# A change to a kernel

A Trainium2 kernel in Tile for eight cores. Each change is traced through the code before it is run; then its result is given, and at the end why.

## The inputs

From the reference program:

~~~python
kernel_name = 'mk_recurrent_d1_jaxref_r8_4fe92c'
~~~

The reference program's inputs, by name, type and shape, before any split over the cores:

~~~text
L0_attn_x: bfloat16 [8, 512, 128]
L0_attn_uv_w: bfloat16 [128, 256]
L0_attn_o_w: bfloat16 [128, 128]
L0_attn_rpe_pos_w: bfloat16 [1, 32]
L0_attn_rpe_ln_w: bfloat16 [3, 32]
L0_attn_rpe_ln_b: bfloat16 [3, 32]
L0_attn_rpe_fc_w: bfloat16 [3, 32, 32]
L0_attn_rpe_out_ln_w: bfloat16 [32]
L0_attn_rpe_out_ln_b: bfloat16 [32]
L0_attn_rpe_out_w: bfloat16 [32, 128]
L0_ffn_W1: bfloat16 [8, 128, 512]
L0_ffn_b1: bfloat16 [8, 512]
L0_ffn_W2: bfloat16 [8, 512, 128]
L0_ffn_b2: bfloat16 [8, 128]
L0_ffn_Wr: bfloat16 [128, 8]
L0_ffn_br: bfloat16 [8]
L0_ffn_gamma: bfloat16 [128]
L0_ffn_beta: bfloat16 [128]
~~~

## The kernel

This version passes the check below. Lines that stand in the diff are not repeated here, as marked.

~~~python
import ml_dtypes
import numpy as np
import concourse.bass as bass
from concourse import mybir
from concourse.libnrt import PhysicalAddress
from concourse.replica_groups import get_dma_mask_from_physical, logical_to_physical_core_id
F32 = mybir.dt.float32
BF = mybir.dt.bfloat16
U32 = mybir.dt.uint32
AF = mybir.ActivationFunctionType
# ... lines 11 to 18 stand in the diff
def _tables():
    idx = (4 * np.arange(128)[None, :] + np.arange(4)[:, None]).reshape(-1)
    k = idx.astype(np.float64) + 0.5
    def cs(rows):
        ang = 2 * np.pi * np.outer(rows, k) / 1024.0
        t = np.stack([np.cos(ang), np.sin(ang)], 1)
        t = t.reshape(4, 128, 2, 512).transpose(1, 0, 2, 3)
# ... lines 26 to 300 stand in the diff
                base = arm.logical - arm.logical % 8
                rank = arm.logical % 8
                phys = [logical_to_physical_core_id(base + r, arm.node_id_4, trn_type="TRN2") for r in range(8)]
                masks = [get_dma_mask_from_physical(p, phys[0]) for p in phys]
# ... lines 305 to 313 stand in the diff
~~~

## The check

Each version is built for the chip and then run in the instruction-level simulator with its race detector on. The run must end, and the outputs must be finite and agree with the reference within bounds. A version can fail by a data race, a semaphore race, a deadlock, NaN or inf, wrong values, a read of memory that it has not written, or a refusal by the build. The simulator fills memory that was never written with NaN and refuses most reads of bytes that still belong to an earlier tile. Tile gives a tile its slot at its first write; tiles of one tag take their slots in the order in which the code first writes them, while other ready work may be reordered; a deadlock over slots is found when the kernel is built.

## Change 1, to the kernel above

~~~diff
--- before.py
+++ after.py
@@ -11,8 +11,6 @@
 ALU = mybir.AluOpType
 AX = mybir.AxisListType
 ET = mybir.EngineType
-N = 512
-D = 128
 EPS = 1e-5
 def input_shard_spec():
     return {"L0_attn_x": (("core_a", "core_b", "hbm"), None, None)}
@@ -26,275 +24,380 @@
         return np.ascontiguousarray(t).astype(ml_dtypes.bfloat16)
     half = cs(idx + 0.5)
     whole = cs(idx.astype(np.float64))
+    whole = np.ascontiguousarray(whole.reshape(128, 4, 2, 2, 256).transpose(3, 0, 1, 2, 4))
     q = np.arange(128)
-    tab = np.zeros((8, 128, 2), np.float32)
+    pack = np.zeros((128, 64 + 24 + 8), np.float32)
+    pack[:, :64] = np.eye(128).astype(ml_dtypes.bfloat16).view(np.float32)
     for r in range(8):
         p = 4 * q + r // 2
         pos = p if r % 2 == 0 else -(p + 1)
-        tab[r, :, 0] = pos
-        tab[r, :, 1] = np.where(np.abs(pos) < 512, 0.99 ** np.abs(pos) / 512.0, 0.0)
-    return half, whole, tab
+        pack[:, 64 + 3 * r] = pos
+        pack[:, 65 + 3 * r] = pos.astype(np.float64) ** 2
+        pack[:, 66 + 3 * r] = np.where(np.abs(pos) < 512, 0.99 ** np.abs(pos) / 1024.0, 0.0)
+    pack[:, 88:96] = np.arange(8)[None, :]
+    return half, whole, pack
 def kernel(tc, ins, outs):
     nc = tc.nc
     out = outs[0]
-    half_np, whole_np, tab_np = _tables()
+    half_np, whole_np, pack_np = _tables()
     half_d = nc.inline_tensor(half_np, name="dft_half")
     whole_d = nc.inline_tensor(whole_np, name="dft_whole")
-    tab_d = nc.inline_tensor(tab_np, name="pos_tab")
-    ident_d = nc.inline_tensor(np.eye(128).astype(ml_dtypes.bfloat16), name="ident_tab")
+    pack_d = nc.inline_tensor(pack_np, name="const_pack")
     x = ins["L0_attn_x"]
     nosync = mybir.DependencyInfo(mybir.DependencyClass.NoSync, mybir.DependencyReason.DATA)
+    V, A, G, T, S = nc.vector, nc.scalar, nc.gpsimd, nc.tensor, nc.sync
     class Chain:
         def __init__(self):
             self.last = None
         def mm(self, *a, **k):
-            i = nc.tensor.matmul(*a, **k)
+            i = T.matmul(*a, **k)
             if self.last is not None:
                 tc.add_manual_dep(i.ins, self.last.ins.name, nosync, reason="bank order")
             self.last = i
             return i
-    with tc.sbuf_pool(name="sb", bufs=1) as sb, tc.psum_pool(name="ps", bufs=1) as ps:
-        xt = sb.tile([128, 4, D], BF, name="xt")
-        nc.sync.dma_start(out=xt[:], in_=x[0].rearrange("(p c) d -> p c d", p=128))
-        pid = nc.sync.partition_id()
-        tab = sb.tile([128, 2], F32, name="tab")
-        nc.sync.dma_start(out=tab[:], in_=tab_d[bass.ds(pid, 1), :, :].rearrange("r p t -> p (r t)"))
-        wrow = sb.tile([128, 32], BF, name="wrow")
-        nc.scalar.dma_start(out=wrow[:], in_=ins["L0_attn_rpe_pos_w"][:, :].to_broadcast([128, 32]))
-        lnp = sb.tile([32, 8], BF, name="lnp")
+    with (
+        tc.sbuf_pool(name="sb", bufs=1) as sb,
+        tc.psum_pool(name="ps", bufs=1) as ps,
+        tc.manual_schedule(engines={ET.PE, ET.Activation, ET.DVE, ET.Pool, ET.SP}),
+    ):
+        def st_(shape, dt, name):
+            return sb.tile(shape, dt, name=name)
+        def pt(shape, dt, name, tag):
+            return ps.tile(shape, dt, name=name, tag=tag)
+        xt = st_([128, 4, 128], BF, "xt")
+        S.dma_start(out=xt[:], in_=x[0].rearrange("(p c) d -> p c d", p=128))
+        pack = st_([128, 96], F32, "pack")
+        S.dma_start(out=pack[:], in_=pack_d[:, :])
+        wrow = st_([128, 32], BF, "wrow")
+        S.dma_start(out=wrow[:], in_=ins["L0_attn_rpe_pos_w"][:, :].to_broadcast([128, 32]))
+        wr = st_([128, 8], BF, "wr")
+        S.dma_start(out=wr[:], in_=ins["L0_ffn_Wr"][:, :])
+        uvw = st_([128, 256], BF, "uvw")
+        S.dma_start(out=uvw[:], in_=ins["L0_attn_uv_w"][:, :])
+        whole = [st_([128, 4, 2, 256], BF, f"whole{i}") for i in range(2)]
+        half = st_([128, 4, 2, 512], BF, "half")
+        for i in range(2):
+            S.dma_start(out=whole[i][:], in_=whole_d[i])
+        b1all = st_([128, 8, 4], BF, "b1all")
+        S.dma_start(out=b1all[:], in_=ins["L0_ffn_b1"][:, :].rearrange("e (p c) -> p e c", c=4))
+        S.dma_start(out=half[:, 0:2], in_=half_d[:, 0:2])
+        S.dma_start(out=half[:, 2:4], in_=half_d[:, 2:4])
+        fcw = st_([32, 3, 32], BF, "fcw")
+        A.dma_start(out=fcw[:], in_=ins["L0_attn_rpe_fc_w"][:, :, :].rearrange("l f g -> f l g"))
+        roww = st_([32, 128], BF, "roww")
+        A.dma_start(out=roww[:], in_=ins["L0_attn_rpe_out_w"][:, :])
+        A.preload_act_table(AF.Sqrt)
+        zero_row = st_([128, 512], BF, "zero_row")
+        G.memset(zero_row[:], 0.0)
+        lnp = st_([32, 8], BF, "lnp")
         with nc.allow_non_contiguous_dma(reason="small"):
-            nc.scalar.dma_start(out=lnp[:, 0:3], in_=ins["L0_attn_rpe_ln_w"][:, :].rearrange("l f -> f l"))
-            nc.scalar.dma_start(out=lnp[:, 4:7], in_=ins["L0_attn_rpe_ln_b"][:, :].rearrange("l f -> f l"))
-            nc.scalar.dma_start(out=lnp[:, 3:4], in_=ins["L0_attn_rpe_out_ln_w"][:].rearrange("(f o) -> f o", o=1))
-            nc.scalar.dma_start(out=lnp[:, 7:8], in_=ins["L0_attn_rpe_out_ln_b"][:].rearrange("(f o) -> f o", o=1))
-        fcw = sb.tile([32, 3, 32], BF, name="fcw")
-        nc.scalar.dma_start(out=fcw[:], in_=ins["L0_attn_rpe_fc_w"][:, :, :].rearrange("l f g -> f l g"))
-        roww = sb.tile([32, D], BF, name="roww")
-        nc.scalar.dma_start(out=roww[:], in_=ins["L0_attn_rpe_out_w"][:, :])
-        ident = sb.tile([128, 128], BF, name="ident")
-        nc.sync.dma_start(out=ident[:], in_=ident_d[:, :])
-        uvw = sb.tile([128, 256], BF, name="uvw")
-        nc.sync.dma_start(out=uvw[:], in_=ins["L0_attn_uv_w"][:, :])
-        wr = sb.tile([128, 8], BF, name="wr")
-        nc.sync.dma_start(out=wr[:], in_=ins["L0_ffn_Wr"][:, :])
-        br = sb.tile([128, 8], BF, name="br")
-        nc.sync.dma_start(out=br[:], in_=ins["L0_ffn_br"][:].rearrange("(o e) -> o e", o=1).to_broadcast([128, 8]))
-        ow = sb.tile([128, 128], BF, name="ow")
-        nc.sync.dma_start(out=ow[:], in_=ins["L0_attn_o_w"][:, :])
-        whole = sb.tile([128, 4, 2, 512], BF, name="whole")
-        half = sb.tile([128, 4, 2, 512], BF, name="half")
-        for c in range(4):
-            nc.sync.dma_start(out=whole[:, c], in_=whole_d[:, c])
-        for c in range(4):
-            nc.sync.dma_start(out=half[:, c], in_=half_d[:, c])
-        gam = sb.tile([128, 128], BF, name="gam")
-        bet = sb.tile([128, 128], BF, name="bet")
-        nc.sync.dma_start(out=gam[:], in_=ins["L0_ffn_gamma"][:].rearrange("(o e) -> o e", o=1).to_broadcast([128, 128]))
-        nc.sync.dma_start(out=bet[:], in_=ins["L0_ffn_beta"][:].rearrange("(o e) -> o e", o=1).to_broadcast([128, 128]))
-        mhalf = sb.tile([128, 8], F32, name="mhalf")
-        nc.gpsimd.memset(mhalf[:], -0.5)
-        ebase = sb.tile([128, 8], F32, name="ebase")
-        nc.gpsimd.memset(ebase[:], float(np.e))
-        ones_bf = sb.tile([128, 128], BF, name="ones_bf")
-        nc.gpsimd.memset(ones_bf[:], 1.0)
-        ones_row = sb.tile([1, 512], BF, name="ones_row")
-        nc.gpsimd.memset(ones_row[:], 1.0)
-        zero_row = sb.tile([1, 512], BF, name="zero_row")
-        nc.gpsimd.memset(zero_row[:], 0.0)
-        lnf = sb.tile([32, 8], F32, name="lnf")
-        nc.vector.tensor_copy(lnf[:], lnp[:])
-        wrf = sb.tile([128, 8], F32, name="wrf")
-        nc.vector.tensor_scalar(wrf[:], wr[:], 1.0 / 512.0, None, ALU.mult)
-        def rstd_of(dst, var, n, name):
-            ve = sb.tile([128, n], F32, name=name + "_ve")
-            nc.gpsimd.tensor_scalar(ve[:], var, EPS, None, ALU.add)
-            nc.gpsimd.tensor_tensor(dst, ve[:], mhalf[:, 0:n], ALU.pow)
-        st = sb.tile([128, 4, 6], F32, name="st")
-        mv = sb.tile([128, 4, 2], F32, name="mv")
-        for c in range(4):
-            nc.vector.bn_stats(st[:, c], xt[:, c])
-            nc.vector.bn_aggr(mv[:, c], st[:, c])
-        rn = sb.tile([128, 2, 4], F32, name="rn")
-        rstd_of(rn[:, 0], mv[:, :, 1], 4, "lnx")
-        nc.vector.scalar_tensor_tensor(rn[:, 1], mv[:, :, 0], -1.0, rn[:, 0], ALU.mult, ALU.mult)
-        xn = sb.tile([128, 4, D], BF, name="xn")
-        for c in range(4):
-            nc.vector.tensor_scalar(xn[:, c], xt[:, c], rn[:, 0, c : c + 1], rn[:, 1, c : c + 1], ALU.mult, ALU.add)
-        xnT_ps = ps.tile([128, 4, 128], BF, name="xnT_ps", tag="b1")
-        for c in range(4):
-            nc.tensor.transpose(xnT_ps[:, c], xn[:, c], ident[:])
-        xnT = sb.tile([128, 4, 128], BF, name="xnT")
-        nc.vector.tensor_copy(xnT[:], xnT_ps[:])
+            G.dma_start(out=lnp[:, 0:3], in_=ins["L0_attn_rpe_ln_w"][:, :].rearrange("l f -> f l"))
+            G.dma_start(out=lnp[:, 4:7], in_=ins["L0_attn_rpe_ln_b"][:, :].rearrange("l f -> f l"))
+            G.dma_start(out=lnp[:, 3:4], in_=ins["L0_attn_rpe_out_ln_w"][:].rearrange("(f o) -> f o", o=1))
+            G.dma_start(out=lnp[:, 7:8], in_=ins["L0_attn_rpe_out_ln_b"][:].rearrange("(f o) -> f o", o=1))
+        br = st_([1, 8], BF, "br")
+        G.dma_start(out=br[:], in_=ins["L0_ffn_br"][:].rearrange("(o e) -> o e", o=1))
+        mhalf = st_([128, 4], F32, "mhalf")
+        G.memset(mhalf[:], -0.5)
+        eps = st_([128, 1], F32, "eps")
+        V.memset(eps[:], EPS)
+        ones_bf = st_([128, 128], BF, "ones_bf")
+        V.memset(ones_bf[:], 1.0)
+        pid = V.partition_id()
+        ident = pack[:, 0:64].bitcast(BF)
+        iota8 = pack[:, 88:96]
+        wu = pt([128, 512], F32, "wu", "b5")
+        for _ in range(9):
+            T.matmul(wu[:], lhsT=zero_row[:, 0:128], rhs=zero_row[:], start=True, stop=True)
+        st = st_([128, 4, 6], F32, "st")
+        mv = st_([128, 4, 2], F32, "mv")
+        for c in range(4):
+            V.bn_stats(st[:, c], xt[:, c])
+        for c in range(4):
+            V.bn_aggr(mv[:, c], st[:, c])
+        sd = st_([128, 4], F32, "sd")
+        A.activation(sd[:], mv[:, :, 1], AF.Sqrt, bias=eps[:, 0:1])
+        A.preload_act_table(AF.Silu)
+        tab = st_([128, 3], F32, "tab")
+        V.tensor_copy(tab[:], pack[:, bass.ds(pid * 3 + 64, 3)])
+        wst = st_([128, 6], F32, "wst")
+        wmv = st_([128, 2], F32, "wmv")
+        V.bn_stats(wst[:], wrow[:])
+        V.bn_aggr(wmv[:], wst[:])
+        rr = [st_([128, 1], F32, f"rr{i}") for i in range(4)]
+        ve = [st_([128, 1], F32, f"ve{i}") for i in range(4)]
+        V.tensor_scalar(ve[0][:], tab[:, 1:2], wmv[:, 1:2], EPS, ALU.mult, ALU.add)
+        G.tensor_tensor(rr[0][:], ve[0][:], mhalf[:, 0:1], ALU.pow)
+        rn = st_([128, 2, 4], F32, "rn")
+        V.reciprocal(rn[:, 0], sd[:])
+        V.scalar_tensor_tensor(rn[:, 1], mv[:, :, 0], -1.0, rn[:, 0], ALU.mult, ALU.mult)
+        hl = st_([128, 2, 8], BF, "hl")
+        rn_f = rn[:].rearrange("p a c -> p (a c)")
+        V.tensor_copy(hl[:, 0], rn_f)
+        V.tensor_sub(hl[:, 1], rn_f, hl[:, 0])
+        m_ps = pt([128, 1], F32, "m_ps", "b7")
+        ch = Chain()
+        k = 0
+        for z in range(2):
+            for c in range(4):
+                ch.mm(m_ps[:], lhsT=xt[:, c], rhs=hl[:, z, c : c + 1], start=(k == 0), stop=False)
+                ch.mm(m_ps[:], lhsT=ones_bf[:], rhs=hl[:, z, 4 + c : 5 + c], start=False, stop=(k == 7))
+                k += 1
+        xn = st_([128, 4, 128], BF, "xn")
+        wrf = st_([128, 8], F32, "wrf")
+        V.tensor_scalar(wrf[:], wr[:], 1.0 / 512.0, None, ALU.mult)
+        V.tensor_scalar(xn[:, 0], xt[:, 0], rn[:, 0, 0:1], rn[:, 1, 0:1], ALU.mult, ALU.add)
+        wc = st_([128, 32], F32, "wc")
+        hn = [st_([128, 32], BF, f"hn{i}") for i in range(4)]
+        V.tensor_scalar(wc[:], wrow[:], wmv[:, 0:1], tab[:, 0:1], ALU.subtract, ALU.mult)
+        V.tensor_scalar(hn[0][:], wc[:], rr[0][:, 0:1], None, ALU.mult)
+        mb = st_([128, 1], F32, "mb")
+        V.tensor_copy(mb[:], m_ps[:])
+        lg_ps = pt([128, 8], F32, "lg_ps", "b7")
+        cl = Chain()
+        cl.mm(lg_ps[:], lhsT=mb[:].to_broadcast([128, 128]), rhs=wrf[:], start=True, stop=False)
+        cl.mm(lg_ps[:], lhsT=ones_bf[0:1, :], rhs=br[:], start=False, stop=True)
+        xnT_ps = pt([128, 4, 128], BF, "xnT_ps", "b1")
+        T.transpose(xnT_ps[:, 0], xn[:, 0], ident)
+        hT = [pt([32, 128], BF, f"hT{i}", "b0") for i in range(1)]
+        T.transpose(hT[0][:], hn[0][:], ident)
+        for c in range(1, 4):
+            V.tensor_scalar(xn[:, c], xt[:, c], rn[:, 0, c : c + 1], rn[:, 1, c : c + 1], ALU.mult, ALU.add)
+            T.transpose(xnT_ps[:, c], xn[:, c], ident)
+        lnf = st_([32, 8], F32, "lnf")
+        V.tensor_copy(lnf[:], lnp[:])
+        lnh = st_([32, 8], F32, "lnh")
+        a = [st_([32, 128], BF, f"a{i}") for i in range(4)]
+        A.activation(a[0][:], hT[0][:], AF.Silu, scale=lnf[:, 0:1], bias=lnf[:, 4:5])
+        lg = st_([128, 8], F32, "lg")
+        V.tensor_copy(lg[:], lg_ps[:])
+        ls = st_([128, 8], F32, "ls")
+        V.max(ls[:], lg[:])
+        ix = st_([128, 8], U32, "ix")
+        V.max_index(ix[:], ls[:], lg[:])
+        xnT = st_([128, 4, 128], BF, "xnT")
         xnT_f = xnT[:].rearrange("d c t -> d (c t)")
-        hl = sb.tile([128, 2, 8], BF, name="hl")
-        rn_f = rn[:].rearrange("p a c -> p (a c)")
-        nc.vector.tensor_copy(hl[:, 0], rn_f)
-        nc.vector.tensor_sub(hl[:, 1], rn_f, hl[:, 0])
-        m_ps = ps.tile([128, 1], F32, name="m_ps", tag="b7")
-        ch = Chain()
-        first = True
-        for c in range(4):
-            for z in range(2):
-                ch.mm(m_ps[:], lhsT=xt[:, c], rhs=hl[:, z, c : c + 1], start=first, stop=False)
-                first = False
-                ch.mm(m_ps[:], lhsT=ones_bf[:], rhs=hl[:, z, 4 + c : 5 + c], start=False, stop=(c == 3 and z == 1))
-        mb = sb.tile([128, 128], F32, name="mb")
-        nc.vector.tensor_copy(mb[:], m_ps[:].to_broadcast([128, 128]))
-        lg_ps = ps.tile([128, 8], F32, name="lg_ps", tag="b7")
-        nc.tensor.matmul(lg_ps[:], lhsT=mb[:], rhs=wrf[:], start=True, stop=True)
-        lg = sb.tile([128, 8], F32, name="lg")
-        nc.vector.tensor_add(lg[:], lg_ps[:], br[:])
-        ls = sb.tile([128, 8], F32, name="ls")
-        nc.vector.max(ls[:], lg[:])
-        ix = sb.tile([128, 8], U32, name="ix")
-        nc.vector.max_index(ix[:], ls[:], lg[:])
-        w1 = [sb.tile([128, 512], BF, name=f"w1_{k}") for k in range(2)]
-        w2 = [sb.tile([128, 4, 128], BF, name=f"w2_{k}") for k in range(2)]
-        b1 = [sb.tile([1, 512], BF, name=f"b1_{k}") for k in range(2)]
-        b2 = [sb.tile([1, 128], BF, name=f"b2_{k}") for k in range(2)]
+        V.tensor_copy(xnT[:], xnT_ps[:])
+        w1 = [st_([128, 512], BF, f"w1_{k}") for k in range(2)]
+        w2 = [st_([128, 4, 128], BF, f"w2_{k}") for k in range(2)]
+        b2 = [st_([1, 128], BF, f"b2_{k}") for k in range(2)]
+        ev = []
         for k in range(2):
-            e = nc.sync.value_load(ix[0:1, k : k + 1], min_val=0, max_val=7)
-            nc.sync.dma_start(out=w1[k][:], in_=ins["L0_ffn_W1"][bass.ds(e, 1), :, :].rearrange("e d f -> (e d) f"))
-            nc.sync.dma_start(out=b1[k][:], in_=ins["L0_ffn_b1"][bass.ds(e, 1), :])
-            nc.sync.dma_start(out=w2[k][:], in_=ins["L0_ffn_W2"][bass.ds(e, 1), :, :].rearrange("e (p c) d -> (e p) c d", p=128))
-            nc.sync.dma_start(out=b2[k][:], in_=ins["L0_ffn_b2"][bass.ds(e, 1), :])
-        dl = sb.tile([128, 8], F32, name="dl")
-        nc.vector.tensor_scalar(dl[:], ls[:], ls[:, 0:1], None, ALU.subtract)
-        ex = sb.tile([128, 8], F32, name="ex")
-        nc.gpsimd.tensor_tensor(ex[:], ebase[:], dl[:], ALU.pow)
-        zs = sb.tile([128, 1], F32, name="zs")
-        nc.vector.reduce_sum(zs[:], ex[:], axis=AX.X)
-        rz = sb.tile([128, 1], F32, name="rz")
-        nc.vector.reciprocal(rz[:], zs[:])
-        dd = sb.tile([128, 1], F32, name="dd")
-        nc.vector.tensor_scalar(dd[:], ex[:, 1:2], ex[:, 0:1], rz[:, 0:1], ALU.subtract, ALU.mult)
-        th = sb.tile([128, 1], F32, name="th")
-        nc.scalar.activation(th[:], dd[:], AF.Tanh, scale=0.5)
-        tw = sb.tile([128, 2], F32, name="tw")
-        nc.vector.tensor_scalar(tw[:, 0:1], th[:], -0.5, 0.5, ALU.mult, ALU.add)
-        nc.vector.tensor_scalar(tw[:, 1:2], th[:], 0.5, 0.5, ALU.mult, ALU.add)
-        u_ps = ps.tile([128, 512], F32, name="u_ps", tag="b2")
-        nc.tensor.matmul(u_ps[:], lhsT=uvw[:, 0:128], rhs=xnT_f, start=True, stop=True)
-        uT = sb.tile([128, 512], BF, name="uT")
-        v_ps = ps.tile([128, 4, 128], F32, name="v_ps", tag="b1")
-        for c in range(4):
-            nc.tensor.matmul(v_ps[:, c], lhsT=xnT[:, c], rhs=uvw[:, 128:256], start=True, stop=True)
-        v = sb.tile([128, 4, 128], BF, name="v")
-        nc.scalar.activation(v[:], v_ps[:], AF.Silu)
-        nc.scalar.activation(uT[:], u_ps[:], AF.Silu)
-        hcur = sb.tile([128, 32], F32, name="h0")
-        nc.vector.tensor_scalar(hcur[:], wrow[:], tab[:, 0:1], None, ALU.mult)
-        hsrc = hcur
-        tt_ps = None
-        for i in range(4):
-            rst = sb.tile([128, 6], F32, name=f"rst{i}")
-            rmv = sb.tile([128, 2], F32, name=f"rmv{i}")
-            nc.vector.bn_stats(rst[:], hsrc[:])
-            nc.vector.bn_aggr(rmv[:], rst[:])
-            rr = sb.tile([128, 1], F32, name=f"rr{i}")
-            rstd_of(rr[:], rmv[:, 1:2], 1, f"rp{i}")
-            hn = sb.tile([128, 32], BF, name=f"hn{i}")
-            nc.vector.tensor_scalar(hn[:], hsrc[:], rmv[:, 0:1], rr[:, 0:1], ALU.subtract, ALU.mult)
-            hT_ps = ps.tile([32, 128], BF, name=f"hT_ps{i}", tag="b0")
-            nc.tensor.transpose(hT_ps[:], hn[:], ident[:])
-            a = sb.tile([32, 128], BF, name=f"a{i}")
-            nc.scalar.activation(a[:], hT_ps[:], AF.Silu, scale=lnf[:, i : i + 1], bias=lnf[:, 4 + i : 5 + i])
-            if i < 3:
-                hsrc = ps.tile([128, 32], F32, name=f"h_ps{i}", tag="b0")
-                nc.tensor.matmul(hsrc[:], lhsT=a[:], rhs=fcw[:, i], start=True, stop=True)
-            else:
-                tt_ps = ps.tile([128, 128], F32, name="tt_ps", tag="b0")
-                nc.tensor.matmul(tt_ps[:], lhsT=a[:], rhs=roww[:], start=True, stop=True)
-        tmine = sb.tile([128, 128], BF, name="tmine")
-        nc.vector.tensor_scalar(tmine[:], tt_ps[:], tab[:, 1:2], None, ALU.mult)
-        tall = sb.tile([128, 8, 128], BF, name="tall")
+            e = S.value_load(ix[0:1, k : k + 1], min_val=0, max_val=7)
+            ev.append(e)
+            S.dma_start(out=w1[k][:], in_=ins["L0_ffn_W1"][bass.ds(e, 1), :, :].rearrange("e d f -> (e d) f"))
+        for k in range(2):
+            S.dma_start(out=w2[k][:], in_=ins["L0_ffn_W2"][bass.ds(ev[k], 1), :, :].rearrange("e (p c) d -> (e p) c d", p=128))
+        for k in range(2):
+            S.dma_start(out=b2[k][:], in_=ins["L0_ffn_b2"][bass.ds(ev[k], 1), :])
+        ow = st_([128, 128], BF, "ow")
+        S.dma_start(out=ow[:], in_=ins["L0_attn_o_w"][:, :])
+        gam = st_([128, 128], BF, "gam")
+        bet = st_([128, 128], BF, "bet")
+        S.dma_start(out=gam[:], in_=ins["L0_ffn_gamma"][:].rearrange("(o e) -> o e", o=1).to_broadcast([128, 128]))
+        S.dma_start(out=bet[:], in_=ins["L0_ffn_beta"][:].rearrange("(o e) -> o e", o=1).to_broadcast([128, 128]))
+        fs = st_([32, 3], F32, "fs")
+        V.reduce_sum(fs[:], fcw[:], axis=AX.X)
+        fn = st_([32, 3], F32, "fn")
+        V.tensor_scalar(fn[:], fs[:], -1.0 / 32.0, None, ALU.mult)
+        fcc = st_([32, 3, 32], BF, "fcc")
+        V.tensor_scalar(fcc[:, 0], fcw[:, 0], fn[:, 0:1], None, ALU.add)
+        h_cur = pt([128, 32], F32, "h1", "b0")
+        T.matmul(h_cur[:], lhsT=a[0][:], rhs=fcc[:, 0], start=True, stop=True)
+        v_ps = pt([128, 4, 128], F32, "v_ps", "b1")
+        for c in range(4):
+            T.matmul(v_ps[:, c], lhsT=xnT[:, c], rhs=uvw[:, 128:256], start=True, stop=True)
+        u_ps = pt([128, 512], F32, "u_ps", "b2")
+        T.matmul(u_ps[:], lhsT=uvw[:, 0:128], rhs=xnT_f, start=True, stop=True)
+        v = st_([128, 4, 128], BF, "v")
+        uT = st_([128, 512], BF, "uT")
+        A.activation(v[:], v_ps[:], AF.Silu)
+        scr = st_([128, 32], F32, "scr")
+        def rpe_norm(i, h):
+            V.tensor_tensor_reduce(scr[:], h[:], h[:], 1.0 / 32.0, EPS, ALU.mult, ALU.add, ve[i][:])
+            G.tensor_tensor(rr[i][:], ve[i][:], mhalf[:, 0:1], ALU.pow)
+            V.tensor_scalar(hn[i][:], h[:], rr[i][:, 0:1], None, ALU.mult)
+            t = pt([32, 128], BF, f"hT{i}", "b0")
+            T.transpose(t[:], hn[i][:], ident)
+            return t
+        def rpe_silu(i, t):
+            A.activation(a[i][:], t[:], AF.Silu, scale=lnf[:, i : i + 1], bias=lnf[:, 4 + i : 5 + i])
+        def rpe_tanh(i, t):
+            th = st_([32, 128], F32, f"rth{i}")
+            z = st_([32, 128], F32, f"rz{i}")
+            A.activation(th[:], t[:], AF.Tanh, scale=lnh[:, i : i + 1], bias=lnh[:, 4 + i : 5 + i])
+            V.tensor_scalar(z[:], t[:], lnf[:, i : i + 1], lnf[:, 4 + i : 5 + i], ALU.mult, ALU.add)
+            V.scalar_tensor_tensor(a[i][:], th[:], 1.0, z[:], ALU.add, ALU.mult)
+        vp = [pt([128, 2, 2, 128], F32, f"vp{i}", f"b{3 + i}") for i in range(2)]
+        vh = [st_([128, 2, 2, 128], BF, f"vh{i}") for i in range(2)]
+        vs = [st_([128, 2, 2, 128], BF, f"vs{i}") for i in range(2)]
+        def fwd(p, tabf, srcf, i, t, kc):
+            cz = Chain()
+            for c in range(4):
+                cz.mm(p[:, t, kc], lhsT=tabf(c, t, 2 * i + kc), rhs=srcf(t, c), start=(c == 0), stop=(c == 3))
+        def vfwd(i, t, kc):
+            fwd(vp[i], lambda c, t, kk: whole[i][:, c, t, kc * 128 : kc * 128 + 128], lambda t, c: v[:, c], i, t, kc)
+        t1 = rpe_norm(1, h_cur)
+        A.activation(uT[:], u_ps[:], AF.Silu)
+        rpe_silu(1, t1)
+        V.tensor_scalar(fcc[:, 1], fcw[:, 1], fn[:, 1:2], None, ALU.add)
+        V.tensor_scalar(fcc[:, 2], fcw[:, 2], fn[:, 2:3], 0.5, ALU.add, ALU.mult)
+        V.tensor_scalar(lnh[:], lnf[:], 0.5, None, ALU.mult)
+        vfwd(0, 0, 0)
+        vfwd(0, 1, 0)
+        h_cur = pt([128, 32], F32, "h2", "b0")
+        T.matmul(h_cur[:], lhsT=a[1][:], rhs=fcc[:, 1], start=True, stop=True)
+        A.preload_act_table(AF.Gelu)
+        vfwd(0, 0, 1)
+        vfwd(0, 1, 1)
+        nmax = st_([128, 1], F32, "nmax")
+        V.tensor_scalar(nmax[:], ls[:, 0:1], -0.5, None, ALU.mult)
+        rt = st_([128, 8], F32, "rt")
+        A.activation(rt[:], ls[:], AF.Tanh, scale=0.5, bias=nmax[:, 0:1])
+        ixf = st_([128, 2], F32, "ixf")
+        V.tensor_copy(ixf[:], ix[:, 0:2])
+        t2 = rpe_norm(2, h_cur)
+        oh = st_([128, 2, 8], F32, "oh")
+        V.tensor_tensor(oh[:], ixf[:].unsqueeze(2).to_broadcast([128, 2, 8]), iota8.unsqueeze(1).to_broadcast([128, 2, 8]), ALU.is_equal)
+        b1m = st_([128, 2, 4, 8], F32, "b1m")
+        b1s = st_([128, 2, 4], F32, "b1s")
+        b1v = b1all[:].rearrange("p e c -> p c e")
+        for k in range(2):
+            V.tensor_tensor(b1m[:, k], b1v, oh[:, k].unsqueeze(1).to_broadcast([128, 4, 8]), ALU.mult)
+        V.reduce_sum(b1s[:], b1m[:], axis=AX.X)
+        rpe_tanh(2, t2)
+        vfwd(1, 0, 0)
+        vfwd(1, 1, 0)
+        h_cur = pt([128, 32], F32, "h3", "b0")
+        T.matmul(h_cur[:], lhsT=a[2][:], rhs=fcc[:, 2], start=True, stop=True)
+        vfwd(1, 0, 1)
+        vfwd(1, 1, 1)
+        ra = st_([128, 8], F32, "ra")
+        V.tensor_scalar(ra[:], rt[:], -1.0, 1.0, ALU.mult, ALU.add)
+        rq = st_([128, 8], F32, "rq")
+        V.reciprocal(rq[:], ra[:])
+        t3 = rpe_norm(3, h_cur)
+        zs = st_([128, 1], F32, "zs")
+        V.reduce_sum(zs[:], rq[:], axis=AX.X)
+        V.tensor_scalar(zs[:], zs[:], -4.0, None, ALU.add)
+        rz = st_([128, 1], F32, "rz")
+        V.reciprocal(rz[:], zs[:])
+        dd = st_([128, 1], F32, "dd")
+        V.tensor_scalar(dd[:], rq[:, 1:2], -1.0, rz[:, 0:1], ALU.add, ALU.mult)
+        th = st_([128, 1], F32, "th")
+        A.activation(th[:], dd[:], AF.Tanh, scale=0.5)
+        rpe_tanh(3, t3)
+        tw = st_([128, 2], F32, "tw")
+        V.tensor_scalar(tw[:, 0:1], th[:], -0.5, 0.5, ALU.mult, ALU.add)
+        V.tensor_scalar(tw[:, 1:2], th[:], 0.5, 0.5, ALU.mult, ALU.add)
+        g_ps = pt([128, 4, 128], F32, "g_ps", "b7")
+        cy = Chain()
+        cy.mm(g_ps[:].rearrange("p c d -> p (c d)"), lhsT=zero_row[:, 0:128], rhs=zero_row[:], start=True, stop=False)
+        for c in range(4):
+            cy.mm(g_ps[:, c], lhsT=xnT[:, c], rhs=ident, start=False, stop=False)
+        w2s = [st_([128, 4, 128], BF, f"w2s_{k}") for k in range(2)]
+        hs = {}
+        def up(k, f):
+            h_ps = pt([128, 512], F32, f"hp_{k}_{f}", f"b{5 + f % 2}")
+            T.matmul(h_ps[:], lhsT=w1[k][:].rearrange("d (p c) -> d c p", c=4)[:, f], rhs=xnT_f, start=True, stop=True)
+            h = st_([128, 4, 128], BF, f"h_{k}_{f}")
+            A.activation(h[:].rearrange("p c t -> p (c t)"), h_ps[:], AF.Gelu, bias=b1s[:, k, f : f + 1])
+            hs[k, f] = h
+        def down(k, f):
+            for c in range(4):
+                cy.mm(g_ps[:, c], lhsT=hs[k, f][:, c], rhs=w2s[k][:, f], start=False, stop=False)
+        up(0, 0)
+        tt_ps = pt([128, 128], F32, "tt_ps", "b0")
+        T.matmul(tt_ps[:], lhsT=a[3][:], rhs=roww[:], start=True, stop=True)
+        tmine = st_([128, 128], BF, "tmine")
+        V.tensor_scalar(tmine[:], tt_ps[:], tab[:, 2:3], None, ALU.mult)
+        tall = st_([128, 8, 128], BF, "tall")
         with tc.collective(replica_groups=[list(range(8))], shared_outs=[tall[:]], sems=1) as cc:
             inc = cc.remote_dma_broadcast_einops(tall[:], tmine[:], remote_sem=cc.sems[0], repeat="R p f -> S p R f")
             cc.wait_inc(cc.sems[0], inc, acquire=[tall[:]])
+        for i in range(2):
+            V.tensor_copy(vh[i][:], vp[i][:])
+            for t in range(2):
+                V.tensor_copy(vs[i][:, t], vh[i][:, 1 - t])
+        up(0, 1)
+        for k in range(2):
+            V.tensor_scalar(w2s[k][:], w2[k][:], tw[:, k : k + 1], None, ALU.mult)
+        down(0, 0)
+        up(0, 2)
+        down(0, 1)
+        up(0, 3)
+        down(0, 2)
+        up(1, 0)
+        down(0, 3)
+        bt = st_([1, 128], F32, "bt")
+        V.tensor_scalar(bt[:], b2[0][:], tw[0:1, 0:1], None, ALU.mult)
+        bc = st_([1, 128], BF, "bc")
+        V.scalar_tensor_tensor(bc[:], b2[1][:], tw[0:1, 1:2], bt[:], ALU.mult, ALU.add)
+        up(1, 1)
+        cy.mm(g_ps[:], lhsT=ones_bf[0:1, :], rhs=bc[:].unsqueeze(1).to_broadcast([1, 4, 128]), start=False, stop=False)
+        down(1, 0)
+        up(1, 2)
+        down(1, 1)
+        up(1, 3)
+        down(1, 2)
+        for c in range(4):
+            cy.mm(g_ps[:, c], lhsT=hs[1, 3][:, c], rhs=w2s[1][:, 3], start=False, stop=(c == 3))
+        A.preload_act_table(AF.Silu)
         tv = tall[:].rearrange("p (c s) d -> p c s d", s=2)
-        ceo = sb.tile([128, 2, 4, 128], BF, name="ceo")
-        nc.vector.tensor_add(ceo[:, 0], tv[:, :, 0], tv[:, :, 1])
-        nc.vector.tensor_sub(ceo[:, 1], tv[:, :, 0], tv[:, :, 1])
-        def forward(src, tab_, tags, name):
-            res = []
+        ceo = st_([128, 2, 4, 128], BF, "ceo")
+        V.tensor_add(ceo[:, 0], tv[:, :, 0], tv[:, :, 1])
+        V.tensor_sub(ceo[:, 1], tv[:, :, 0], tv[:, :, 1])
+        ap_ = [pt([128, 2, 2, 128], F32, f"ap{i}", f"b{1 + i}") for i in range(2)]
+        ah = [st_([128, 2, 2, 128], BF, f"ah{i}") for i in range(2)]
+        for i in range(2):
             for t in range(2):
-                p = ps.tile([128, 4, 128], F32, name=f"{name}{t}", tag=tags[t])
-                cz = Chain()
-                for kc in range(4):
-                    for c in range(4):
-                        cz.mm(p[:, kc], lhsT=tab_[:, c, t, kc * 128 : kc * 128 + 128], rhs=src(t, c), start=(c == 0), stop=(c == 3))
-                res.append(p)
-            return res
-        vh_ps = forward(lambda t, c: v[:, c], whole, ("b3", "b4"), "vh_ps")
-        vh = [sb.tile([128, 4, 128], BF, name=f"vh{t}") for t in range(2)]
-        nc.vector.tensor_copy(vh[0][:], vh_ps[0][:])
-        nc.scalar.copy(vh[1][:], vh_ps[1][:])
-        ah_ps = forward(lambda t, c: ceo[:, t, c], half, ("b1", "b2"), "ah_ps")
-        ah = [sb.tile([128, 4, 128], BF, name=f"ah{t}") for t in range(2)]
-        nc.vector.tensor_copy(ah[0][:], ah_ps[0][:])
-        nc.scalar.copy(ah[1][:], ah_ps[1][:])
-        pr = [sb.tile([128, 4, 128], BF, name=f"pr{t}") for t in range(4)]
-        nc.vector.tensor_mul(pr[0][:], vh[0][:], ah[0][:])
-        nc.vector.tensor_mul(pr[1][:], vh[1][:], ah[1][:])
-        nc.gpsimd.tensor_mul(pr[2][:], vh[0][:], ah[1][:])
-        nc.vector.tensor_mul(pr[3][:], vh[1][:], ah[0][:])
-        yh = [sb.tile([128, 4, 128], BF, name=f"yh{t}") for t in range(2)]
-        nc.vector.tensor_sub(yh[0][:], pr[0][:], pr[1][:])
-        nc.vector.tensor_add(yh[1][:], pr[2][:], pr[3][:])
-        y_ps = ps.tile([128, 512], F32, name="y_ps", tag="b3")
+                for kc in range(2):
+                    fwd(ap_[i], lambda c, t, kk: half[:, c, t, kk * 128 : kk * 128 + 128], lambda t, c: ceo[:, t, c], i, t, kc)
+            A.copy(ah[i][:], ap_[i][:])
+        gst = st_([128, 4, 6], F32, "gst")
+        gmv = st_([128, 4, 2], F32, "gmv")
+        for c in range(4):
+            V.bn_stats(gst[:, c], g_ps[:, c])
+        for c in range(4):
+            V.bn_aggr(gmv[:, c], gst[:, c])
+        gr = st_([128, 4], F32, "gr")
+        gv = st_([128, 4], F32, "gv")
+        V.tensor_scalar(gv[:], gmv[:, :, 1], EPS, None, ALU.add)
+        G.tensor_tensor(gr[:], gv[:], mhalf[:], ALU.pow)
+        yh = [st_([128, 2, 2, 128], BF, f"yh{i}") for i in range(2)]
+        y_ps = pt([128, 512], F32, "y_ps", "b3")
         cz = Chain()
-        for t in range(2):
-            for c in range(4):
-                cz.mm(y_ps[:], lhsT=yh[t][:, c], rhs=half[:, c, t], start=(t == 0 and c == 0), stop=(t == 1 and c == 3))
-        zT = sb.tile([128, 512], BF, name="zT")
-        nc.vector.tensor_mul(zT[:], y_ps[:], uT[:])
-        s_ps = ps.tile([128, 4, 128], F32, name="s_ps", tag="b4")
-        for c in range(4):
-            nc.tensor.matmul(s_ps[:, c], lhsT=zT[:, c * 128 : c * 128 + 128], rhs=ow[:], start=True, stop=True)
-        g_ps = ps.tile([128, 4, 128], F32, name="g_ps", tag="b7")
-        cy = Chain()
-        cy.mm(g_ps[:].rearrange("p c d -> p (c d)"), lhsT=zero_row[:, 0:128], rhs=zero_row[:], start=True, stop=False)
-        for c in range(4):
-            cy.mm(g_ps[:, c], lhsT=xnT[:, c], rhs=ident[:], start=False, stop=False)
-        for k in range(2):
-            w2s = sb.tile([128, 4, 128], BF, name=f"w2s_{k}")
-            nc.vector.tensor_scalar(w2s[:], w2[k][:], tw[:, k : k + 1], None, ALU.mult)
-            for f in range(4):
-                h_ps = ps.tile([128, 512], F32, name=f"h_ps_{k}_{f}", tag=f"b{5 + f % 2}")
-                hc = Chain()
-                hc.mm(h_ps[:], lhsT=w1[k][:].rearrange("d (p c) -> d c p", c=4)[:, f], rhs=xnT_f, start=True, stop=False)
-                hc.mm(h_ps[:], lhsT=b1[k][:].rearrange("d (p c) -> d c p", c=4)[:, f], rhs=ones_row[:], start=False, stop=True)
-                h = sb.tile([128, 4, 128], BF, name=f"h_{k}_{f}")
-                nc.scalar.activation(h[:].rearrange("p c t -> p (c t)"), h_ps[:], AF.Gelu)
-                for c in range(4):
-                    cy.mm(g_ps[:, c], lhsT=h[:, c], rhs=w2s[:, f], start=False, stop=False)
-        bt = sb.tile([1, 128], F32, name="bt")
-        nc.vector.tensor_scalar(bt[:], b2[0][:], tw[0:1, 0:1], None, ALU.mult)
-        bc = sb.tile([1, 4, 128], BF, name="bc")
-        for c in range(4):
-            nc.vector.scalar_tensor_tensor(bc[:, c], b2[1][:], tw[0:1, 1:2], bt[:], ALU.mult, ALU.add)
-        cy.mm(g_ps[:].rearrange("p c d -> p (c d)"), lhsT=ones_row[:, 0:128], rhs=bc[:].rearrange("p c d -> p (c d)"), start=False, stop=True)
-        gst = sb.tile([128, 4, 6], F32, name="gst")
-        gmv = sb.tile([128, 4, 2], F32, name="gmv")
-        for c in range(4):
-            nc.vector.bn_stats(gst[:, c], g_ps[:, c])
-            nc.vector.bn_aggr(gmv[:, c], gst[:, c])
-        gr = sb.tile([128, 4], F32, name="gr")
-        rstd_of(gr[:], gmv[:, :, 1], 4, "lng")
-        gn = sb.tile([128, 4, 128], BF, name="gn")
-        for c in range(4):
-            nc.vector.tensor_scalar(gn[:, c], g_ps[:, c], gmv[:, c, 0:1], gr[:, c : c + 1], ALU.subtract, ALU.mult)
-        gm = sb.tile([128, 4, 128], BF, name="gm")
-        nc.vector.tensor_mul(gm[:], gn[:], gam[:].unsqueeze(1).to_broadcast([128, 4, 128]))
-        gb = sb.tile([128, 4, 128], BF, name="gb")
-        nc.vector.tensor_add(gb[:], gm[:], bet[:].unsqueeze(1).to_broadcast([128, 4, 128]))
-        gs = sb.tile([128, 4, 128], BF, name="gs")
-        nc.scalar.activation(gs[:], gb[:], AF.Silu)
-        sg = sb.tile([128, 4, 128], F32, name="sg")
-        nc.vector.tensor_mul(sg[:], s_ps[:], gs[:])
-        o = sb.tile([128, 4, 128], BF, name="o")
-        nc.vector.tensor_add(o[:], sg[:], xt[:])
-        oall = sb.tile([128, 8, 512], BF, name="oall")
+        for i in range(2):
+            P = st_([128, 2, 2, 128], BF, f"P{i}")
+            Q = st_([128, 2, 2, 128], BF, f"Q{i}")
+            V.tensor_mul(P[:], vh[i][:], ah[i][:])
+            V.tensor_mul(Q[:], vs[i][:], ah[i][:])
+            V.tensor_sub(yh[i][:, 0], P[:, 0], P[:, 1])
+            V.tensor_add(yh[i][:, 1], Q[:, 0], Q[:, 1])
+            for kc in range(2):
+                for t in range(2):
+                    cz.mm(y_ps[:], lhsT=yh[i][:, t, kc], rhs=half[:, 2 * i + kc, t], start=(i + kc + t == 0), stop=(i + kc + t == 3))
+        gn = st_([128, 4, 128], BF, "gn")
+        gnb = st_([128, 4], F32, "gnb")
+        V.scalar_tensor_tensor(gnb[:], gmv[:, :, 0], -1.0, gr[:], ALU.mult, ALU.mult)
+        for c in range(4):
+            A.activation(gn[:, c], g_ps[:, c], AF.Identity, scale=gr[:, c : c + 1], bias=gnb[:, c : c + 1])
+        gm = st_([128, 4, 128], BF, "gm")
+        V.tensor_mul(gm[:], gn[:], gam[:].unsqueeze(1).to_broadcast([128, 4, 128]))
+        gb = st_([128, 4, 128], BF, "gb")
+        V.tensor_add(gb[:], gm[:], bet[:].unsqueeze(1).to_broadcast([128, 4, 128]))
+        gs = st_([128, 4, 128], BF, "gs")
+        A.activation(gs[:], gb[:], AF.Silu)
+        zT = st_([128, 512], BF, "zT")
+        V.tensor_mul(zT[:], y_ps[:], uT[:])
+        s_ps = pt([128, 4, 128], F32, "s_ps", "b4")
+        for c in range(4):
+            T.matmul(s_ps[:, c], lhsT=zT[:, c * 128 : c * 128 + 128], rhs=ow[:], start=True, stop=True)
+        sg = st_([128, 4, 128], F32, "sg")
+        V.tensor_mul(sg[:], s_ps[:], gs[:])
+        o = st_([128, 4, 128], BF, "o")
+        V.tensor_add(o[:], sg[:], xt[:])
+        oall = st_([128, 8, 512], BF, "oall")
         o_f = o[:].rearrange("p c d -> p (c d)")
         with tc.collective(replica_groups=[list(range(8))], shared_outs=[oall[:]], sems=7) as cc:
             for arm in tc.SwitchCoreId([ET.Pool, ET.SP], n=256):
@@ -305,9 +408,9 @@
                 dst = PhysicalAddress.from_phys(phys[0])
                 if rank == 0:
                     cc.wait_entry_barrier(synchronizes=[oall[:]])
-                    nc.sync.dma_start(out=out[0].rearrange("(p c) d -> p (c d)", p=128), in_=o_f)
+                    S.dma_start(out=out[0].rearrange("(p c) d -> p (c d)", p=128), in_=o_f)
                     for r in range(1, 8):
                         cc.wait_inc(cc.sems[r - 1], bin(masks[r]).count("1"), acquire=[oall[:, r]])
-                        nc.sync.dma_start(out=out[r].rearrange("(p c) d -> p (c d)", p=128), in_=oall[:, r])
+                        S.dma_start(out=out[r].rearrange("(p c) d -> p (c d)", p=128), in_=oall[:, r])
                 else:
                     cc.remote_dma(oall[:, rank], o_f, remote_sem=cc.sems[rank - 1], pid=dst.pnc, routing_id=arm.pa.rid, dma_engine_mask=masks[rank])
~~~

### Trace

1. The diff in order.
- Constants N and D are removed.
- Tables: `whole` is split in two halves; `pack` [128,96] F32 holds the identity, three position columns per rank and an iota.
- Scheduling: `tc.manual_schedule` covers five engines.
- Loads are reordered; `b1all`, `br` [1,8], `wu` (b5), `sd`, and a dynamic `tab` slice are new.
- Router: `mb` is [128,1] broadcast, the bias goes through the PE, and softmax goes through tanh.
- The rpe chain gets centred weights, `tensor_tensor_reduce`, and tanh forms for layers 2 and 3.
- The DFT works by halves: `vp` on b3/b4, `ap` on b1/b2.
- The FFN up/down is interleaved, with the b1 bias inside the activation; `g_ps` is on b7.
- The output part only renames `nc.sync` to `S`.

2. Does `ident` hold an identity? `np.eye(128)` as bf16 is 256 bytes per row, which is 64 floats, stored in `pack[:, :64]`. `pack[:, 0:64].bitcast(BF)` gives [128,128]. The DMA moves raw bytes. Rank columns are 64+3r to 66+3r, so rank 0 takes 64..66 and rank 7 takes 85..87. `bass.ds(pid * 3 + 64, 3)` matches, and 88..95 is the iota. No overlap.

3. `whole`: (128,4,2,512) becomes (128,4,2,2,256), and transpose (3,0,1,2,4) gives [2,128,4,2,256]. `whole[i][:, c, t, kc * 128 : ...]` therefore addresses global columns 256i+128kc. For i=1, kc=1 that is 384..511, the old kc=3. `half` keeps its layout and uses kk = 2i+kc. These indices agree.

4. Slots, bufs=1, in program order.
- b0: hT0, h1, hT1, h2, hT2, h3, hT3, tt_ps. Before `h1` is written, `A.activation(a[0]...)` has been coded; before hT1, both reads of h1 are coded; h2 follows `rpe_silu(1, t1)`; h3 follows `rpe_tanh(2, t2)`; tt_ps follows `rpe_tanh(3, t3)`.
- b1: xnT_ps (read by the xnT copy), v_ps (read into `v`), ap0.
- b2: u_ps (read into `uT`), ap1.
- b3: vp0 (copied to vh0), y_ps. b4: vp1, s_ps.
- b5: wu, hp_0_0, hp_0_2, hp_1_0, hp_1_2. b6: hp_0_1 to hp_1_3.
- b7: m_ps, lg_ps, g_ps.
Every last reader is coded before the next first write, so per-engine program order makes no slot cycle. Eight tags take the eight banks.

5. PE order against late data: could an early PE instruction wait on something that needs a later one? `down(0,0)` needs `w2s[0]`, coded before it on V. V reaches `w2s` after copying `vp`, whose matmuls precede `up(0,0)`. The adds on `tall` come after all V work that the FFN matmuls need. `ap_` matmuls follow `ceo`. No backward edge appears.

6. PSUM bits. `m_ps` starts only at k=0 and stops at 7. `lg_ps` starts with the fp32 product and adds the K=1 bias. `vp` has four groups per bank, each run to its end before the next; a later `first_mm` clears bits, not data, as the Trainium skill states for PSUM. `g_ps` is opened by a full-bank zero matmul; every later write has start=False. The last matmuls stop only on c=3, and the skill says `last_mm` has no effect on hardware. `y_ps` starts at sum 0 and stops at sum 3, each hit once.

7. Router numbers. rt = tanh(d/2), rq = 1/(1-rt) = (1+e^d)/2. The sum of eight is 4+Σ/2; minus 4 is Σ/2. `dd` = ((e^d1 - 1)/2)/(Σ/2), the old (ex1-ex0)/zs. d ≤ 0 gives 1-rt ≥ 1, so no division by zero.

8. Rpe numbers. Layer 0: w·pos has variance pos²·var(w) and deviation (w-mean)·pos; both are formed. Later layers subtract the row mean of `fcw`, so h has about zero mean and mean square is the variance. `rpe_tanh` yields (1+tanh(z/2))·z = 2·silu(z); layer 2's factor is cancelled by the 0.5 in `fcc[:, 2]`, and layer 3's by 1/1024 in place of 1/512.

9. Biases. `b1all[p,e,c]` = b1[e,4p+c]; `up` column p for f is 4p+f; `b1s[:, k, f]` selects by `oh`. Aligned. For k=1, f=3, p=127 it is element 511. `bc` reaches all four chunks by a step-0 moving operand.

10. Products: P0-P1 = vr·ar-vi·ai; `vs` swaps t, so Q0+Q1 = vi·ar+vr·ai. Same as before.

11. Operand legality: `V.tensor_tensor_reduce(scr[:], h[:], h[:], ...)` takes `h` from PSUM twice. The Trainium skill's PSUM page says a VectorE instruction may take at most one PSUM tensor input, the second being read as zeros without an error. On such a reading `ve` is EPS, `rr` about 316, and layers 1 to 3 are badly scaled. Whether the simulator or the build enforces this for the same access pattern twice is not shown by the printed lines. It stays open as the one real hazard, leading to F, or to H if the build checks.

12. GpSimd: `pow` operands `ve`, `gv`, `mhalf` are all SBUF. ScalarE reads `g_ps` with [128,1] scale and bias. `gn` follows the last down matmul. V's `bn_stats` reads and A's `gn` reads of b7 are separated by `gmv`, `gv`, `gr`. V's `rpe_tanh` read of hT shares b0 with A's read, and Tile serializes same-bank pairs of two engines.

13. Collectives: `tall` and `oall` keep their waits and sems 1 and 7; `tmine` precedes the broadcast. Unaltered semaphore counts.

14. Weighing: slots, order, indices and algebra close. The riskiest access is `h[:], h[:]` in step 11. No printed line closes it, but the failure depends on whether the simulator applies that chip rule. All other lines favour a run within bounds, so a pass is the forecast, with wrong values as the main alternative.

Verdict before the run: it passes the check (chance of passing: 60 in 100).

### Result

The version was refused by the build.

~~~text
AssertionError: custom_op TENSOR_TENSOR_REDUCE: in0 and in1 are both PSUM; copy one to SBUF first
~~~

## Trying a fix

Step 11 found this fault: the message's TENSOR_TENSOR_REDUCE is the call in `rpe_norm`, whose in0 and in1 are both `h[:]`, the PSUM tiles h1 to h3. The build does enforce the rule. Here an fp32 SBUF copy is to feed both inputs.

~~~diff
--- before.py
+++ after.py
@@ -215,5 +215,7 @@
         scr = st_([128, 32], F32, "scr")
         def rpe_norm(i, h):
-            V.tensor_tensor_reduce(scr[:], h[:], h[:], 1.0 / 32.0, EPS, ALU.mult, ALU.add, ve[i][:])
+            hf = st_([128, 32], F32, f"hf{i}")
+            V.tensor_copy(hf[:], h[:])
+            V.tensor_tensor_reduce(scr[:], hf[:], hf[:], 1.0 / 32.0, EPS, ALU.mult, ALU.add, ve[i][:])
             G.tensor_tensor(rr[i][:], ve[i][:], mhalf[:, 0:1], ALU.pow)
             V.tensor_scalar(hn[i][:], h[:], rr[i][:, 0:1], None, ALU.mult)
~~~

Both inputs of the reduction now lie in SBUF, and the fp32 copy leaves their values unchanged. The three tiles hf1 to hf3 take 128 bytes per partition each and no PSUM slot; every read of `h` still precedes the next b0 tile. No other printed VectorE call takes two PSUM inputs. The refusal came during the build, so a later refusal, a race or an error in the reduction's scale and seed may still have been hidden. Chance of passing: 71 in 100.

The patched version was refused by the build.

~~~text
ValueError: add_manual_dep: a NoSync edge I-190 (traced at kernel.py:53) -> I-189 (traced at kernel.py:53) (reason: bank order) is not allowed inside a manual_schedule() region
~~~

### A second try, on top of the first

The first fault is gone: the two-PSUM refusal no longer appears, and another build refusal that it may have hidden now shows. The message rejects a NoSync edge from I-190 to I-189 with reason "bank order". That is the string in `Chain.mm`, which calls `tc.add_manual_dep` from the second matmul of every chain on. Change 1 kept that call but put all chains, from `ch` on `m_ps` to `cz` on `y_ps`, inside `tc.manual_schedule` over five engines; this region does not allow the edge. With this region kept as it is, the repair has to keep each chain's order without it. With PE scheduled manually, its matmuls are issued in the order in which they are coded, which is what every edge asked for. So the edge goes in the one helper, leaving the region and all chain calls in place.

~~~diff
--- before.py
+++ after.py
@@ -45,15 +45,8 @@
     pack_d = nc.inline_tensor(pack_np, name="const_pack")
     x = ins["L0_attn_x"]
-    nosync = mybir.DependencyInfo(mybir.DependencyClass.NoSync, mybir.DependencyReason.DATA)
     V, A, G, T, S = nc.vector, nc.scalar, nc.gpsimd, nc.tensor, nc.sync
     class Chain:
-        def __init__(self):
-            self.last = None
         def mm(self, *a, **k):
-            i = T.matmul(*a, **k)
-            if self.last is not None:
-                tc.add_manual_dep(i.ins, self.last.ins.name, nosync, reason="bank order")
-            self.last = i
-            return i
+            return T.matmul(*a, **k)
     with (
         tc.sbuf_pool(name="sb", bufs=1) as sb,
~~~

No printed line adds a manual edge any more, so this refusal cannot recur. Each chain's opening matmul is coded before its later ones, and the interleaved `cy` writes to `g_ps` never restart its bank, so code order on PE keeps every sum. The second refusal again came before a run: the two collectives inside the manual region, the scale and seed of the reduction, and the fp32 and bf16 operands of `lg_ps` remain untested. Chance of passing: 72 in 100.

The patched version passed the check.

The pass confirms that the SBUF copy and the removed edges together clear both refusals, and that the outputs agree within bounds in the simulator; the patched version was not run on a chip. The patch cures both faults for the check. It adds one VectorE copy in each of the three `rpe_norm` calls and gives up only the recorded edges; manual scheduling stays. The first hunk was not run to the end without the second.

## Why change 1 failed

Two rules decide the case. The first is the operand limit on the Trainium skill's PSUM page, that a VectorE instruction may take at most one tensor input from PSUM; the build holds this reduction to it, the same tile named twice included. Before the change `bn_stats` read `hsrc` as its only tensor input.

The second comes from the second run: no NoSync edge may be added by hand between two instructions inside a `manual_schedule()` region over all five engines, as here. Before the change `Chain` added its edges where no such region stood.

On a chip. The build refuses this version, so no program exists and nothing reaches a chip.

The trace in hindsight. Step 11 reached the exact line and cited the right limit, then left it open: "Whether the simulator or the build enforces this for the same access pattern twice is not shown". Step 14 then weighed an unclosed hazard below the steps that closed and forecast a pass.

The assumption was that naming one tile twice might be exempt or unchecked. The limit counts tensor inputs, and the page gives the second one as zeros, which spoils `ve`. So a pass needed both the build and the simulator to leave the rule out.

The second fault was missed, so step 11 is wrong to call the reduction "the one real hazard", and step 14 is wrong that "All other lines favour a run within bounds". Step 1 lists `tc.manual_schedule` over five engines, but no step sets it against the `tc.add_manual_dep` that `Chain.mm` kept. The printed lines show the two together, though not that the build forbids the pair.

The slot orders in step 4 and the operand placements in step 12 hold.

To carry over. When a change adds a two-input VectorE instruction, trace each tensor input to the pool that made it; two PSUM inputs, the same tile named twice included, break the PSUM page's limit, and for `tensor_tensor_reduce` the build refuses them. When a change puts code under `tc.manual_schedule` over all five engines, look for helpers that still add NoSync edges by hand, which the build refuses there.
